# Graph network: neighbour-mixing layers, bucketed edge sums, node update

A Trainium2 kernel in raw Bass, and a series of changes to it. Each change is traced through the code, then its result is given.

`build` runs four phases in order, each with its own queue of work per engine, ordered by semaphores whose counts only rise within a phase. Phase A scatters the 21250 edges into bucketed records, multiplies weight matrices together, and counts edges into an adjacency through one-hot matmuls that accumulate in PSUM. Phase B runs the node layers with matrices split into a high and a low F32R part. Phase C walks 176 edge tiles in groups of four, from features through variance and edge product to sums per bucket, and phase D turns those sums into the node output. SBUF tensors come from context stacks, so buffers allocated after an `early` stack closes lie over the bytes that it used.

## The inputs

The reference program's inputs, by name, type and shape:

~~~text
x: float32 [1250, 512]
src: int32 [21250]
dst: int32 [21250]
edge_attr_4: float32 [21250, 4]
L0_gnn_Ws_self: float32 [3, 512, 512]
L0_gnn_Ws_neigh: float32 [3, 512, 512]
L0_gnn_bs: float32 [3, 512]
L1_gnn_mesh_nfeat: float32 [40962, 512]
L1_gnn_emb_W0: float32 [4, 512]
L1_gnn_emb_b0: float32 [512]
L1_gnn_emb_W1: float32 [512, 512]
L1_gnn_emb_b1: float32 [512]
L1_gnn_emb_g: float32 [512]
L1_gnn_emb_b: float32 [512]
L1_gnn_edge_W0: float32 [1536, 512]
L1_gnn_edge_b0: float32 [512]
L1_gnn_edge_W1: float32 [512, 512]
L1_gnn_edge_b1: float32 [512]
L1_gnn_edge_g: float32 [512]
L1_gnn_edge_beta: float32 [512]
L1_gnn_node_W0: float32 [1024, 512]
L1_gnn_node_b0: float32 [512]
L1_gnn_node_W1: float32 [512, 512]
L1_gnn_node_b1: float32 [512]
L1_gnn_node_g: float32 [512]
L1_gnn_node_beta: float32 [512]
~~~

## The kernel

This version passes the check below. Parts that the changes do not touch are left out, as marked.

~~~python
from contextlib import ExitStack
import concourse.bass as bass
from concourse import mybir
F32 = mybir.dt.float32
F32R = mybir.dt.float32r
BF16 = mybir.dt.bfloat16
I32 = mybir.dt.int32
I16 = mybir.dt.int16
ALU = mybir.AluOpType
ACT = mybir.ActivationFunctionType
AX = mybir.AxisListType
ds = bass.ds
P = 128
N = 1250
E = 21250
D = 512
A4 = 4
KC = D // P
NB = 10
NPB = N // NB
EP, EC = 125, E // 125
TILES = (E + NB * P) // P
REC = 8
F_DST, F_SRC, F_DSTG, F_ATTR = 0, 1, 2, 3
STK = 32
EPS = 1e-5
SCAT = 17
GROUP = 4
GROUPS = TILES // GROUP
SQUARE_BLOCKS = (slice(0, 3), slice(1, 4), slice(2, 4), slice(0, 4, 3))
# ... lines 31 to 38 left out
class Chain:
    def __init__(self, engine, sem):
        self.engine, self.sem, self.n = engine, sem, 0
    def after(self, ins):
        self.n += 1
        ins.then_inc(self.sem, 1)
        self.engine.wait_ge(self.sem, self.n)
def rows(vector):
    return vector.rearrange("(a n) -> a n", a=1)
def columns(vector):
    return vector.rearrange("(k p) -> p k", p=P)
def chunked(matrix):
    return matrix.rearrange("(k p) n -> p k n", p=P)
def phase_a(nc, ctx, t, scratch, keep):
    def sb(name, shape, dt=F32):
        return ctx.enter_context(nc.sbuf_tensor("a_" + name, shape, dt))
    def sem(name):
        semaphores.append(nc.alloc_semaphore("a_" + name))
        return semaphores[-1]
    semaphores = []
    bank = [ctx.enter_context(nc.psum_tensor(f"a_bank{i}", [P, 512], F32)) for i in range(8)]
# ... lines 60 to 84 left out
    jobs_out = [sb(f"jobs_out{i}", [P, D]) for i in range(2)]
    rows_out = [sb(f"rows_out{i}", [1, D]) for i in range(2)]
    mesh = [sb(f"mesh{i}", [NPB, D]) for i in range(2)]
    mesh_t = [sb(f"mesh_t{i}", [P, KC, P]) for i in range(2)]
    mesh_out = [sb(f"mesh_out{i}", [NPB, D]) for i in range(2)]
    src_grid, dst_grid = sb("src_grid", [P, NB * P], I16), sb("dst_grid", [P, P], I16)
    ones16, zeros16 = sb("ones16", [P, 2], BF16), sb("zeros16", [P, 512], BF16)
    with ExitStack() as early:
        w1 = [early.enter_context(nc.sbuf_tensor(f"a_w1_{i}", [P, KC, D], F32)) for i in range(2)]
    hot_src = [sb(f"hot_src{i}", [P, NB * P], BF16) for i in range(GROUP)]
    hot_dst = [sb(f"hot_dst{i}", [P, P], BF16) for i in range(GROUP)]
    k, recs = keep, keep["recs"]
    edges_in, weights_in, vecs_in = sem("edges_in"), sem("weights_in"), sem("vecs_in")
    pool_const, dve_const = sem("pool_const"), sem("dve_const")
    pads_out, dve_chain = sem("pads_out"), sem("dve_chain")
    totals_ok, totals_mm, rows_ok, tables_ok = (sem(n) for n in ("totals_ok", "totals_mm", "rows_ok", "tables_ok"))
    staged, tick = sem("staged"), sem("tick")
    scattered = [sem(f"scattered{i}") for i in range(2)]
# ... lines 103 to 107 left out
    job_out = [sem(f"job_out{i}") for i in range(2)]
    mesh_in = [sem(f"mesh_in{i}") for i in range(2)]
    mesh_stored = [sem(f"mesh_stored{i}") for i in range(2)]
    mesh_turned, mesh_t_ok, mesh_mm, mesh_ok = (sem(n) for n in ("mesh_turned", "mesh_t_ok", "mesh_mm", "mesh_ok"))
    hot_ok, count_mm, counts_out = sem("hot_ok"), sem("count_mm"), sem("counts_out")
    counts_copied, wiped = sem("counts_copied"), sem("wiped")
    gate = [sem(f"gate{i}") for i in range(2)]
    def open_gates(engine, u):
        engine.wait_ge(tables_ok, 1)
        with engine.Fori(0, TILES // 2) as i:
            engine.wait_ge(wiped, engine.value_load(k["tile_bucket1"][0:1, ds(2 * i + u, 1)], min_val=1, max_val=NB))
            engine.sem_inc(gate[u], 1)
    matrices = [("square1", w1t[0], w1t[0]), ("fold_edge", w1gt[0], w0a), ("square2", w1t[1], w1t[1]),
                ("fold_node1", w1gt[0], wnb), ("fold_node2", w1gt[1], wnb)]
    vectors = [("lin1", cols[0][:, 0], w1t[0]), ("fold_edge_b", cols[0][:, 1], w0a), ("lin2", cols[1][:, 0], w1t[1]),
               ("edge_shift", cols[0][:, 2], w0a), ("node_r1", cols[0][:, 1], wnb),
               ("node_r2", cols[1][:, 1], wnb), ("node_count", shift_sum, wnb)]
    NJ = len(matrices) * KC
    ctx.callback(nc.all_engine_barrier)
    ctx.callback(lambda: nc.clear_and_free_semaphores(semaphores))
    block = ctx.enter_context(nc.Block())
    @block.sync
    def _(sp):
        sp.dma_start(dst_i[:], t["dst"].rearrange("(p j) -> p j", p=EP)).then_inc(edges_in, 16)
        sp.dma_start(src_i[:], t["src"].rearrange("(p j) -> p j", p=EP)).then_inc(edges_in, 16)
        sp.dma_start(attr_in[:], t["edge_attr_4"].rearrange("(p j) a -> p (j a)", p=EP)).then_inc(edges_in, 16)
        sp.wait_ge(dve_const, 3)
        sp.dma_start(scratch["records"].rearrange("(p t) f -> p (t f)", p=P), pads[:]).then_inc(pads_out, 16)
        sp.dma_start(w1[0][:], chunked(t["L1_gnn_emb_W1"])).then_inc(weights_in, 16)
        sp.dma_start(w1[1][:], chunked(t["L1_gnn_edge_W1"])).then_inc(weights_in, 16)
        sp.dma_start(w0a[:], chunked(t["L1_gnn_edge_W0"][0:D, :])).then_inc(weights_in, 16)
        sp.dma_start(w0b[:], chunked(t["L1_gnn_edge_W0"][D:2 * D, :])).then_inc(weights_in, 16)
        sp.dma_start(wnb[:], chunked(t["L1_gnn_node_W0"][D:2 * D, :])).then_inc(weights_in, 16)
        for i, names in enumerate((("emb_b1", "emb_g", "emb_b"), ("edge_b1", "edge_g", "edge_beta"))):
            for j, name in enumerate(names):
                sp.dma_start(vecs[i][:, j, :], columns(t["L1_gnn_" + name]),
                             allow_slow_non_contiguous=True).then_inc(vecs_in, 16)
        for n in range(2):
            sp.dma_start(mesh[n][:], t["L1_gnn_mesh_nfeat"][n * NPB:(n + 1) * NPB, :]).then_inc(mesh_in[n], 16)
        sp.dma_start(k["h"][:], t["x"].rearrange("(b p) d -> p b d", p=NPB)).then_inc(next_in, 16)
        sp.dma_start(k["w0"][:], chunked(t["L0_gnn_Ws_self"][0])).then_inc(next_in, 16)
        sp.dma_start(k["w1"][:], chunked(t["L0_gnn_Ws_neigh"][0])).then_inc(next_in, 16)
        for j in range(NJ):
            name, i = matrices[j // KC][0], j % KC
            sp.wait_ge(job_out_ok, j + 1)
            sp.dma_start(scratch[name][i * P:(i + 1) * P, :], jobs_out[j % 2][:]).then_inc(job_out[j % 2], 16)
        for r in range(len(vectors)):
            sp.wait_ge(row_out_ok, r + 1)
            sp.dma_start(rows(scratch[vectors[r][0]]), rows_out[r % 2][:]).then_inc(job_out[r % 2], 16)
        with sp.Fori(0, NB // 2 - 1) as i:
            for u in range(2):
                sp.wait_ge(mesh_turned, 2 * i + u + 1)
                sp.dma_start(mesh[u][:], t["L1_gnn_mesh_nfeat"][ds((2 * i + 2 + u) * NPB, NPB), :]).then_inc(mesh_in[u], 16)
            for u in range(2):
                sp.wait_ge(mesh_ok, 2 * i + u + 1)
                sp.dma_start(scratch["mesh_table"][ds((2 * i + u) * NPB, NPB), :], mesh_out[u][:]).then_inc(mesh_stored[u], 16)
        for u in range(2):
            n = NB - 2 + u
            sp.wait_ge(mesh_ok, n + 1)
            sp.dma_start(scratch["mesh_table"][n * NPB:(n + 1) * NPB, :], mesh_out[u][:]).then_inc(mesh_stored[u], 16)
        for u in range(2):
            sp.wait_ge(scattered[u], 16 * EC // 2)
        sp.dma_start(recs[:], scratch["records"].rearrange("(p t) f -> p t f", p=P)).then_inc(recs_in, 16)
        for u in range(2):
            sp.wait_ge(job_out[u], 16 * (NJ // 2) + 16 * ((len(vectors) + 1 - u) // 2))
            sp.wait_ge(mesh_stored[u], 16 * NB // 2)
        sp.wait_ge(next_in, 48)
        open_gates(sp, 0)
    @block.gpsimd
    def _(pool):
        pool.iota(dst_grid[:], [[1, P]], base=0, channel_multiplier=0).then_inc(pool_const, 1)
        pool.iota(src_grid[:], [[NPB, NB], [1, P]], base=0, channel_multiplier=0).then_inc(pool_const, 1)
        pool.iota(tile_no[:], [[1, TILES + 1]], base=0, channel_multiplier=0,
                  allow_small_or_imprecise_dtypes=True).then_inc(pool_const, 1)
        pool.iota(k["grid"][:], [[1, P]], base=0, channel_multiplier=0,
                  allow_small_or_imprecise_dtypes=True).then_inc(pool_const, 1)
        pool.wait_ge(dve_const, 2)
        pool.affine_select(out=k["ident"][:], in_=k["ident"][:], compare_op=ALU.not_equal, fill=1.0, base=0,
                           pattern=[[-1, P]], channel_multiplier=1).then_inc(pool_const, 1)
        pool.affine_select(out=before[:], in_=before[:], compare_op=ALU.is_gt, fill=0.0, base=0,
                           pattern=[[1, P]], channel_multiplier=-1).then_inc(pool_const, 1)
        def stage(u, j, fixed):
            at = slice((2 * j + u) * SCAT, (2 * j + u + 1) * SCAT) if fixed else ds((2 * j + u) * SCAT, SCAT)
            if not fixed:
                pool.wait_ge(scattered[u], j * (16 * SCAT))
                pool.sem_inc(tick, 1)
            pool.tensor_copy(stage_row[u][:], row_i[:, at]).then_inc(staged, 1)
            pool.tensor_copy(stage_rec[u][:], record[:, at, :]).then_inc(staged, 1)
            pool.wait_ge(staged, (2 * j + u + 1) * 2)
            if not fixed:
                pool.sem_inc(tick, 1)
            for c in range(SCAT):
                pool.indirect_dma_start(scratch["records"], bass.IndirectOffsetOnAxis(ap=stage_row[u][:, c:c + 1], axis=0),
                                        stage_rec[u][:, c, :], None).then_inc(scattered[u], 16)
        pool.wait_ge(pads_out, 16)
        pool.wait_ge(rows_ok, 1)
        for u in range(2):
            stage(u, 0, True)
        with pool.Fori(1, EC // (2 * SCAT)) as j:
            for u in range(2):
                stage(u, j, False)
        open_gates(pool, 1)
    @block.vector
    def _(dve):
        chain = Chain(dve, dve_chain)
        dve.memset(k["ident"][:], 0.0).then_inc(dve_const, 1)
        dve.memset(before[:], 1.0).then_inc(dve_const, 1)
        chain.after(dve.memset(pads[:], 0.0))
        dve.memset(pads[:].rearrange("p (t f) -> p t f", f=REC)[:, :, F_DST:F_DST + 1], -1.0).then_inc(dve_const, 1)
        dve.memset(ones[:], 1.0).then_inc(dve_const, 1)
        dve.memset(ones16[:], 1.0).then_inc(dve_const, 1)
        dve.memset(zeros16[:], 0.0).then_inc(dve_const, 1)
        dve.memset(zero[:], 0.0)
        dve.memset(record[:, :, F_ATTR + A4:], 0.0)
# ... lines 222 to 374 left out
    def _(pe):
# ... lines 376 to 405 left out
        for r in range(len(vectors)):
# ... lines 407 to 413 left out
            last.then_inc(job_mm, 1)
        def turn(n, u, fixed):
            pe.wait_ge(mesh_in[u], 16 if fixed else (n - u) * 8 + 16)
            if not fixed:
                pe.wait_ge(mesh_t_ok, n - 1)
            for c in range(KC):
                last = pe.transpose(bank[4 + u][:, c * P:c * P + NPB], mesh[u][:, c * P:(c + 1) * P], k["ident"][0:NPB, 0:NPB])
            last.then_inc(mesh_turned, 1)
        def multiply(n, u, fixed):
            pe.wait_ge(mesh_t_ok, n + 1)
            if not fixed:
# ... lines 425 to 438 left out
        pe.wait_ge(dve_const, 7)
        pe.wait_ge(row_out_ok, len(vectors))
        pe.wait_ge(tables_ok, 1)
        for b in range(4):
            pe.matmul(bank[b][:], zeros16[:, 0:P], zeros16[:], start=True, stop=False, skip_group_check=True)
        def count(n, u, fixed):
            pe.wait_ge(hot_ok, n + 1)
            pe.wait_ge(gate[u % 2], n // 2 + 1 if fixed else (n - u % 2 + 2) // 2)
            for s in range(NB):
                pe.matmul(bank[s // 4][:, (s % 4) * P:(s % 4 + 1) * P], hot_src[u][:, s * P:(s + 1) * P], hot_dst[u][:],
                          start=False, stop=False, skip_group_check=True)
            pe.matmul(bank[3][:, 0:2], hot_dst[u][:], ones16[:], start=False, stop=False,
                      skip_group_check=True).then_inc(count_mm, 1)
        pe.sem_inc(wiped, 1)
        for u in range(GROUP):
            count(u, u, True)
        with pe.Fori(1, GROUPS) as i:
            for u in range(GROUP):
                count(GROUP * i + u, u, False)
def need(engine, sem, value):
    if not isinstance(value, int) or value > 0:
        engine.wait_ge(sem, value)
def pairs(engine, body):
    body(0)
    with engine.Fori(1, NB // 2 - 1) as i:
        body(i)
    body(NB // 2 - 1)
def tile_of(tensor, n):
    return tensor[:, n, :] if isinstance(n, int) else tensor[:, ds(n, 1), :].rearrange("p a b -> p (a b)")
def node_rows(matrix, n):
    return matrix[n * NPB:(n + 1) * NPB, :] if isinstance(n, int) else matrix[ds(n * NPB, NPB), :]
LAYERS = 3
EXACT = 4096
def phase_b(nc, ctx, t, scratch, keep):
    def sb(name, shape, dt=F32):
        return ctx.enter_context(nc.sbuf_tensor("b_" + name, shape, dt))
    def sem(name):
        return ctx.enter_context(nc.semaphore("b_" + name))
    bank = [ctx.enter_context(nc.psum_tensor(f"b_bank{i}", [P, 512], F32)) for i in range(8)]
# ... lines 478 to 512 left out
    PASSES = LAYERS + 1
    def column(tensor, n):
        return tensor[:, n:n + 1] if isinstance(n, int) else tensor[:, ds(n, 1)]
# ... lines 516 to 519 left out
    def _(sp):
        for q in range(PASSES):
            if q:
                sp.wait_ge(w_split, q)
                for i in range(2):
                    sp.dma_start(w[i][:], chunked(weights[q][i])).then_inc(w_in, 16)
            if q < LAYERS:
                if q:
                    sp.wait_ge(self_ok, NB * q)
                sp.dma_start(bias[0][:], rows(t["L0_gnn_bs"][q]).broadcast_to([NPB, D])).then_inc(bias_in, 16)
        sp.wait_ge(self_ok, NB * LAYERS)
        sp.dma_start(bias[0][:], rows(t["L1_gnn_node_b0"]).broadcast_to([NPB, D])).then_inc(bias_in, 16)
        sp.dma_start(bias[1][:], rows(t["L1_gnn_edge_b0"]).broadcast_to([NPB, D])).then_inc(bias_in, 16)
        sp.dma_start(bias2[:], rows(scratch["edge_shift"]).broadcast_to([NPB, D])).then_inc(bias_in, 16)
        def residual(i):
            for u in range(2):
                n = 2 * i + u
                need(sp, res_ok, n - 1)
                sp.dma_start(x[u][:], node_rows(t["x"], n)).then_inc(x_in[u], 16)
            for u in range(2):
                n = 2 * i + u
                sp.wait_ge(h_ok, NB * (LAYERS - 1) + n + 1)
                sp.dma_start(node_rows(scratch["x1"], n), tile_of(h, n)).then_inc(x1_stored[u], 16)
        pairs(sp, residual)
        def results(i):
            for u in range(2):
                n = 2 * i + u
                sp.wait_ge(u_lo_ok, NB * LAYERS + n + 1)
                sp.dma_start(node_rows(scratch["node_own"], n), out[u][:, 0, :]).then_inc(stored[u], 16)
                sp.dma_start(node_rows(scratch["dst_table"], n), out[u][:, 1, :]).then_inc(stored[u], 16)
        pairs(sp, results)
        for u in range(2):
            sp.wait_ge(x1_stored[u], 16 * NB // 2)
            sp.wait_ge(stored[u], 32 * NB // 2)
    @block.gpsimd
    def _(pool):
        for q in range(1, PASSES):
            pool.wait_ge(w_in, 32 * q)
            pool.wait_ge(prod_mm, NB * q)
            for i in range(2):
                pool.tensor_copy(w_hi[i][:], w[i][:]).then_inc(split_step, 1)
            pool.wait_ge(split_step, 2 * q)
            pool.tensor_tensor(w_lo[0][:], w[0][:], w_hi[0][:].bitcast(F32), ALU.subtract)
            pool.tensor_tensor(w_lo[1][:], w[1][:], w_hi[1][:].bitcast(F32), ALU.subtract).then_inc(w_split, 1)
        def deviation(i):
            for u in range(2):
                n = 2 * i + u
                pool.wait_ge(var_ok, n + 1)
                pool.sem_inc(tick, 1)
                pool.tensor_tensor(dev[u][:, 1:2], dev[u][:, 0:1], k["half"][0:NPB, :], ALU.pow).then_inc(dev_ok, 1)
        pairs(pool, deviation)
    @block.vector
    def _(dve):
# ... lines 573 to 579 left out
        def low(g, u):
            dve.wait_ge(ht_hi_ok, g + 1)
            need(dve, prod_mm, g - 1)
            dve.tensor_tensor(ht_lo[u][:, :, 0:NPB], spread(turn_bank[u]), ht_hi[u][:, :, 0:NPB].bitcast(F32),
                              ALU.subtract).then_inc(ht_lo_ok, 1)
        for q in range(PASSES):
            def evacuate(i, q=q):
                for u in range(2):
# ... lines 588 to 592 left out
                    if q < LAYERS:
                        dve.tensor_tensor(tile_of(h, n), self_bank[u][0:NPB, :], bias[0][:], ALU.add).then_inc(self_ok, 1)
                        dve.wait_ge(u_hi_ok, g + 1)
                        dve.tensor_tensor(tile_of(u_lo, n), neigh_bank[u][0:NPB, :], tile_of(u_hi, n).bitcast(F32),
                                          ALU.subtract).then_inc(u_lo_ok, 1)
                    else:
                        if not (isinstance(n, int) and n < 2):
                            dve.wait_ge(stored[u], (n - u) * 16)
                        dve.tensor_tensor(out[u][:, 0, :], self_bank[u][0:NPB, :], bias[0][:], ALU.add)
                        dve.tensor_tensor(out[u][:, 1, :], neigh_bank[u][0:NPB, :], bias[1][:], ALU.add).then_inc(u_lo_ok, 1)
            dve.wait_ge(bias_in, 16 * (q + 1) if q < LAYERS else 16 * (q + 3))
            if q == LAYERS:
                chain.after(dve.tensor_tensor(bias[1][:], bias[1][:], bias2[:], ALU.add))
# ... lines 606 to 610 left out
            def rest(n, u, q=q):
# ... lines 612 to 614 left out
                dve.tensor_tensor(a_lo[u][:], tile_of(k["adj"], n)[0:NPB, :], a_hi[u][:].bitcast(F32),
                                  ALU.subtract).then_inc(a_lo_ok, 1)
            def mix(i, q=q):
                for u in range(2):
                    n = 2 * i + u
                    g = NB * q + n
                    if not (isinstance(n, int) and n == NB - 1):
                        rest(n + 1, 1 - u)
                    else:
                        low(g + 1, 0)
                    dve.wait_ge(sum_mm, g + 1)
                    need(dve, h_ok, g - 1)
                    dve.scalar_tensor_tensor(out=mixed[u][:], in0=sum_bank[u][0:NPB, :], scalar=column(inv_degree, n),
                                             in1=tile_of(h, n), op0=ALU.mult, op1=ALU.add).then_inc(mixed_ok, 1)
                if q < LAYERS - 1:
                    return
                for u in range(2):
                    n = 2 * i + u
# ... lines 633 to 645 left out
                for u in range(2):
                    n = 2 * i + u
                    dve.wait_ge(dev_ok, n + 1)
                    dve.tensor_scalar(tile_of(h, n), mixed[u][:], moments[u][:, 0:1], dev[u][:, 1:2],
                                      ALU.subtract, ALU.mult).then_inc(h_ok, 1)
            rest(0, 0)
            if q == 0:
# ... lines 653 to 661 left out
    def _(act):
        def copy_h(q, n, u):
            g = NB * q + n
            if q:
                act.wait_ge(h_ok, NB * (q - 1) + n + 1)
            need(act, turned, g - 1)
            act.activation(hc[u][:], tile_of(h, n), ACT.Copy).then_inc(hc_ok, 1)
        def convert(q, n, u):
            need(act, sum_mm, NB * q + n - 1)
            act.activation(a_hi[u][:], tile_of(k["adj"], n)[0:NPB, :], ACT.Copy).then_inc(a_hi_ok, 1)
        def high(g, u):
            act.wait_ge(turned, g + 1)
# ... lines 674 to 763 left out
def phase_c(nc, ctx, t, scratch, keep):
    def sb(name, shape, dt=F32):
        return ctx.enter_context(nc.sbuf_tensor("c_" + name, shape, dt))
    def sem(name):
        return ctx.enter_context(nc.semaphore("c_" + name))
    def psum(name, width=512):
        return ctx.enter_context(nc.psum_tensor("c_" + name, [P, 512], F32))
# ... lines 771 to 786 left out
    from_src = [sb(f"from_src{i}", [P, D]) for i in range(4)]
    from_dst = [sb(f"from_dst{i}", [P, D]) for i in range(4)]
    pt_f = [sb(f"pt_f{i}", [P, KC, P]) for i in range(2)]
    pt_hi = [sb(f"pt_hi{i}", [P, KC, P], F32R) for i in range(2)]
    pt_lo = [sb(f"pt_lo{i}", [P, KC, P], F32R) for i in range(2)]
    p = [sb(f"p{i}", [P, D]) for i in range(2)]
    hot = [sb(f"hot{i}", [P, P], F32R) for i in range(4)]
    var = [sb(f"var{i}", [P, 4]) for i in range(4)]
    dev = [sb(f"dev{i}", [P, 4]) for i in range(4)]
    with ExitStack() as early:
        def sb_early(name, shape, dt=F32):
            return early.enter_context(nc.sbuf_tensor("c_" + name, shape, dt))
        staging = [sb_early(f"staging{i}", [P, KC, D]) for i in range(3)]
        w0_f, w0_hi, w0_lo = sb_early("w0_f", [A4 + 1, D]), sb_early("w0_hi", [A4 + 1, D], F32R), sb_early("w0_lo", [A4 + 1, D], F32R)
    h = [sb(f"h{i}", [P, D]) for i in range(2)]
    ht_hi = [sb(f"ht_hi{i}", [P, KC, P], F32R) for i in range(2)]
    ht_lo = [sb(f"ht_lo{i}", [P, KC, P], F32R) for i in range(2)]
    rp_hi = [sb(f"rp_hi{i}", [P, D], F32R) for i in range(4)]
    rp_lo = [sb(f"rp_lo{i}", [P, D], F32R) for i in range(4)]
    rh_hi = [sb(f"rh_hi{i}", [P, D], F32R) for i in range(2)]
    rh_lo = [sb(f"rh_lo{i}", [P, D], F32R) for i in range(2)]
    k = keep
    mat_in = [sem(f"mat_in{i}") for i in range(3)]
    small_in, split_ok, mat_hi_ok = sem("small_in"), sem("split_ok"), sem("mat_hi_ok")
    opened = sem("opened")
    rows_split, placed, set_up, tick, w0_zero = sem("rows_split"), sem("placed"), sem("set_up"), sem("tick"), sem("w0_zero")
    attr_hi_ok, stack_ok, stack_turned, attr_t_ok = (sem(n) for n in ("attr_hi_ok", "stack_ok", "stack_turned", "attr_t_ok"))
    pt_mm, p_mm, pt_hi_ok, pt_f_ok, p_ok, pt_lo_ok = (sem(n) for n in ("pt_mm", "p_mm", "pt_hi_ok", "pt_f_ok", "p_ok", "pt_lo_ok"))
    var1_mm, var1_ok, bound1_ok, dev1_ok = (sem(n) for n in ("var1_mm", "var1_ok", "bound1_ok", "dev1_ok"))
    at_ok, added_ok, edge_mm, z_ok, h_ok = (sem(n) for n in ("at_ok", "added_ok", "edge_mm", "z_ok", "h_ok"))
# ... lines 817 to 823 left out
    sums_mm, sums_read, sums_left = sem("sums_mm"), sem("sums_read"), sem("sums_left")
    def steps(engine, step):
        for u in range(GROUP):
            step(0, u)
        with engine.Fori(1, GROUPS - 1) as i:
            for u in range(GROUP):
                step(i, u)
        for u in range(GROUP):
            step(GROUPS - 1, u)
    def at(tensor, n, width=1):
        return tensor[:, n:n + width] if isinstance(n, int) else tensor[:, ds(n, width)]
    def exists(n):
        return not isinstance(n, int) or 0 <= n < TILES
    block = ctx.enter_context(nc.Block())
    @block.sync
    def _(sp):
        sp.dma_start(w0_f[0:A4, :], t["L1_gnn_emb_W0"]).then_inc(small_in, 16)
        sp.dma_start(w0_f[A4:A4 + 1, :], rows(t["L1_gnn_emb_b0"])).then_inc(small_in, 16)
        sp.dma_start(staging[0][:], chunked(scratch[mats[0]])).then_inc(mat_in[0], 16)
        for i, name in enumerate(biases):
            sp.dma_start(bias[:, i, :], rows(scratch[name]).broadcast_to([P, D])).then_inc(bias_in, 16)
        sp.wait_ge(rows_split, 2)
        sp.wait_ge(w0_zero, 1)
        for j in range(GROUP):
            base = STK * j
            sp.dma_start(w0[base:base + 5, :].bitcast(F32), w0_hi[:].bitcast(F32)).then_inc(placed, 16)
            sp.dma_start(w0[base + 5:base + 10, :].bitcast(F32), w0_lo[:].bitcast(F32)).then_inc(placed, 16)
            sp.dma_start(w0[base + 10:base + 14, :].bitcast(F32), w0_hi[0:A4, :].bitcast(F32)).then_inc(placed, 16)
        for i in (1, 2):
            sp.dma_start(staging[i][:], chunked(scratch[mats[i]])).then_inc(mat_in[i], 16)
    @block.gpsimd
    def _(pool):
        def build_stack(g):
            rec = k["recs"][:, g * GROUP:(g + 1) * GROUP, :] if isinstance(g, int) else k["recs"][:, ds(g * GROUP, GROUP), :]
            attr = rec[:, :, F_ATTR:F_ATTR + A4]
            if not isinstance(g, int) or g:
# ... lines 860 to 865 left out
            pool.tensor_copy(stack[:, :, 5:5 + A4], attr_hi[:].bitcast(F32))
            pool.tensor_tensor(stack[:, :, 10:10 + A4], attr, attr_hi[:].bitcast(F32), ALU.subtract).then_inc(stack_ok, 1)
        def gather(n, u):
            if not isinstance(n, int) or n >= 4:
                pool.wait_ge(h_ok, n - 3)
                pool.sem_inc(tick, 1)
            pool.tensor_copy(at_nodes[u][:], node_at[:, n, :] if isinstance(n, int)
                             else node_at[:, ds(n, 1), :].rearrange("p a b -> p (a b)")).then_inc(at_ok, 1)
            pool.wait_ge(at_ok, n + 1)
            pool.sem_inc(tick, 1)
# ... lines 876 to 903 left out
        steps(pool, step)
        pool.wait_ge(bound2_ok, TILES)
        pool.tensor_tensor(dev[3][:, 1:2], var[3][:, 3:4], k["half"][:], ALU.pow).then_inc(dev2_ok, 1)
    @block.vector
    def _(dve):
# ... lines 909 to 916 left out
        dve.memset(w0[:].bitcast(F32), 0.0).then_inc(w0_zero, 1)
        dve.wait_ge(w0_zero, 1)
        dve.memset(stack[:, :, A4:A4 + 1], 1.0)
        dve.memset(stack[:, :, 2 * A4 + 1:2 * A4 + 2], 1.0).then_inc(set_up, 1)
        dve.wait_ge(rows_split, 1)
        dve.tensor_tensor(w0_lo[:], w0_f[:], w0_hi[:].bitcast(F32), ALU.subtract).then_inc(rows_split, 1)
        def split(i):
            dve.wait_ge(mat_hi_ok, i + 1)
            dve.tensor_tensor(m_lo[i][:], staging[i][:], m_hi[i][:].bitcast(F32), ALU.subtract).then_inc(split_ok, 1)
        def low_p(n, u):
            dve.wait_ge(pt_f_ok, n + 1)
            need(dve, edge_mm, n - 1)
            dve.tensor_tensor(pt_lo[u % 2][:], pt_f[u % 2][:], pt_hi[u % 2][:].bitcast(F32), ALU.subtract).then_inc(pt_lo_ok, 1)
        def low_rh(n, u):
            dve.wait_ge(rh_hi_ok, n + 1)
            need(dve, sums_mm, n - 1)
            dve.scalar_tensor_tensor(out=rh_lo[u % 2][:], in0=h[u % 2][:], scalar=dev[u][:, 1:2], in1=rh_hi[u % 2][:].bitcast(F32),
                                     op0=ALU.mult, op1=ALU.subtract).then_inc(rh_lo_ok, 1)
            dve.tensor_scalar(hot[u][:], k["grid"][:], at(dst_in, n), None, ALU.is_equal).then_inc(hot_ok, 1)
        def leave(n):
# ... lines 937 to 954 left out
        def low_ht(n, u):
            dve.wait_ge(ht_hi_ok, n + 1)
            need(dve, var2_mm, n - 1)
            dve.tensor_tensor(ht_lo[u % 2][:], turn_bank[:].rearrange("p (k n) -> p k n", k=KC), ht_hi[u % 2][:].bitcast(F32),
                              ALU.subtract).then_inc(ht_lo_ok, 1)
        def step(i, u):
            n = GROUP * i + u
# ... lines 962 to 976 left out
            dve.scalar_tensor_tensor(out=rp_lo[u][:], in0=p[u % 2][:], scalar=dev[u][:, 0:1], in1=rp_hi[u][:].bitcast(F32),
                                     op0=ALU.mult, op1=ALU.subtract).then_inc(rp_lo_ok, 1)
            dve.wait_ge(edge_mm, n + 1)
            dve.wait_ge(added_ok, n + 1)
            dve.scalar_tensor_tensor(out=from_src[u][:], in0=edge_bank[:], scalar=dev[u][:, 0:1], in1=from_src[u][:],
                                     op0=ALU.mult, op1=ALU.add).then_inc(z_ok, 1)
            if exists(n - 1):
                variance2(n - 1, (u - 1) % 4)
        low_p(0, 0)
        for i in range(3):
            split(i)
        steps(dve, step)
        last = TILES - 1
        low_ht(last, 3)
        leave(last - 2)
        low_rh(last - 1, 2)
        variance2(last, 3)
        leave(last - 1)
        low_rh(last, 3)
        leave(last)
    @block.scalar
    def _(act):
        act.wait_ge(small_in, 32)
        act.activation(w0_hi[:], w0_f[:], ACT.Copy).then_inc(rows_split, 1)
        def turn_out(g):
            act.wait_ge(stack_turned, g + 1)
            act.activation(attr_t[:], turn_bank[:, 0:P], ACT.Copy).then_inc(attr_t_ok, 1)
        def hidden(n, u):
            act.wait_ge(pt_mm, n + 1)
            need(act, pt_lo_ok, n - 1)
            need(act, edge_mm, n - 1)
            act.activation(pt_hi[u % 2][:], feat_bank[:].rearrange("p (k n) -> p k n", k=KC), ACT.Silu).then_inc(pt_hi_ok, 1)
            act.activation(pt_f[u % 2][:], feat_bank[:].rearrange("p (k n) -> p k n", k=KC), ACT.Silu).then_inc(pt_f_ok, 1)
        def hidden_rows(n, u):
            act.wait_ge(p_mm, n + 1)
            need(act, rp_lo_ok, n - 1)
            act.activation(p[u % 2][:], feat_bank[:], ACT.Silu).then_inc(p_ok, 1)
        def high_rh(n, u):
            act.wait_ge(dev2_ok, n + 1)
            need(act, sums_mm, n - 1)
            act.activation(rh_hi[u % 2][:], h[u % 2][:], ACT.Copy, scale=dev[u][:, 1:2]).then_inc(rh_hi_ok, 1)
        def high_ht(n, u):
            act.wait_ge(h_turned, n + 1)
            need(act, var2_mm, n - 1)
            act.activation(ht_hi[u % 2][:], turn_bank[:].rearrange("p (k n) -> p k n", k=KC), ACT.Copy).then_inc(ht_hi_ok, 1)
        def bias_into(bank, m, bank_set):
            act.activation(bank[:], bias[:, m, :], ACT.Copy).then_inc(bank_set, 1)
        def step(i, u):
            n = GROUP * i + u
# ... lines 1026 to 1042 left out
            need(act, sums_mm, n - 3)
            act.activation(rp_hi[u][:], p[u % 2][:], ACT.Copy, scale=dev[u][:, 0:1]).then_inc(rp_hi_ok, 1)
            act.wait_ge(z_ok, n + 1)
            need(act, rh_lo_ok, n - 1)
            need(act, h_turned, n - 1)
            act.activation(h[u % 2][:], from_src[u][:], ACT.Silu).then_inc(h_ok, 1)
            if exists(n + 1):
                bias_into(edge_bank, 1, edge_set)
        turn_out(0)
        hidden(0, 0)
        hidden_rows(0, 0)
        act.wait_ge(bias_in, 48)
        act.wait_ge(opened, 1)
        bias_into(var1_bank, 0, var1_set)
        bias_into(edge_bank, 1, edge_set)
        for i in range(3):
            act.wait_ge(mat_in[i], 16)
            act.activation(m_hi[i][:], staging[i][:], ACT.Copy).then_inc(mat_hi_ok, 1)
        steps(act, step)
        last = TILES - 1
        act.wait_ge(var2_ok, last)
        bias_into(var2_bank, 2, var2_set)
        high_ht(last, 3)
        high_rh(last - 1, 2)
        high_rh(last, 3)
    @block.tensor
    def _(pe):
# ... lines 1070 to 1072 left out
        def features(n, u):
            need(pe, p_ok, n)
            part = slice(STK * u, STK * (u + 1))
            for c in range(KC):
                last = pe.matmul(feat_bank[:, c * P:(c + 1) * P], w0[part, c * P:(c + 1) * P], attr_t[part, :],
                                 start=True, stop=True, skip_group_check=True)
            last.then_inc(pt_mm, 1)
        def feature_rows(n, u):
            pe.wait_ge(pt_f_ok, n + 1)
            part = slice(STK * u, STK * (u + 1))
            pe.matmul(feat_bank[:], attr_t[part, :], w0[part, :], start=True, stop=True).then_inc(p_mm, 1)
# ... lines 1084 to 1091 left out
        def turn_h(n, u):
            pe.wait_ge(h_ok, n + 1)
            need(pe, ht_lo_ok, n)
            for c in range(KC):
                last = pe.transpose(turn_bank[:, c * P:(c + 1) * P], h[u % 2][:, c * P:(c + 1) * P], k["ident"][:])
            last.then_inc(h_turned, 1)
        def variance2(n, u):
            pe.wait_ge(ht_lo_ok, n + 1)
            pe.wait_ge(var2_set, n + 1)
            square(var2_bank, (ht_hi[u % 2], ht_lo[u % 2]), 2).then_inc(var2_mm, 1)
        def sums(n, u):
            pe.wait_ge(rp_lo_ok, n + 1)
            pe.wait_ge(hot_ok, n + 1)
            pe.wait_ge(sums_left, pe.value_load(at(k["tile_bucket1"][0:1, :], n), min_val=1, max_val=NB))
            for bank, part in ((sum_p_bank, rp_hi[u]), (sum_p_bank, rp_lo[u]), (sum_h_bank, rh_hi[u % 2]), (sum_h_bank, rh_lo[u % 2])):
                pe.matmul(bank[:], hot[u][:], part[:], start=False, stop=False, skip_group_check=True)
            pe.matmul(sum_r_bank[:, 0:4], hot[u][:].bitcast(F32), dev[u][:], start=False, stop=False,
                      skip_group_check=True).then_inc(sums_mm, 1)
        def step(i, u):
            n = GROUP * i + u
            if u == GROUP - 1 and exists(n + 1):
                pe.wait_ge(attr_t_ok, i + 2)
            if exists(n + 1):
                features(n + 1, (u + 1) % 4)
            if isinstance(n, int) and n == 0:
                pe.wait_ge(split_ok, 1)
            pe.wait_ge(pt_lo_ok, n + 1)
            pe.wait_ge(var1_set, n + 1)
            square(var1_bank, (pt_hi[u % 2], pt_lo[u % 2]), 0).then_inc(var1_mm, 1)
            if exists(n + 1):
                feature_rows(n + 1, (u + 1) % 4)
            if exists(n - 1):
                turn_h(n - 1, (u - 1) % 4)
            pe.wait_ge(edge_set, n + 1)
            if isinstance(n, int) and n == 0:
                pe.wait_ge(split_ok, 3)
            for c in range(KC):
                left = (pt_hi[u % 2][:, c, :], pt_lo[u % 2][:, c, :])
                pe.matmul(edge_bank[:], left[0], m_hi[1][:, c, :], start=False, stop=False, skip_group_check=True)
                pe.matmul(edge_bank[:], left[0], m_lo[1][:, c, :], start=False, stop=False, skip_group_check=True)
                last = pe.matmul(edge_bank[:], left[1], m_hi[1][:, c, :], start=False, stop=(c == KC - 1), skip_group_check=True)
            last.then_inc(edge_mm, 1)
# ... lines 1134 to 1143 left out
        pe.sem_inc(sums_left, 1)
        pe.wait_ge(placed, 16 * 3 * GROUP)
        turn_stack(0)
        pe.wait_ge(attr_t_ok, 1)
        features(0, 0)
        feature_rows(0, 0)
        steps(pe, step)
        last = TILES - 1
        turn_h(last, 3)
        sums(last - 1, 2)
        variance2(last, 3)
        sums(last, 3)
def phase_d(nc, ctx, t, scratch, keep, out_dram):
    def sb(name, shape, dt=F32):
        return ctx.enter_context(nc.sbuf_tensor("d_" + name, shape, dt))
    def sem(name):
        return ctx.enter_context(nc.semaphore("d_" + name))
    def psum(name):
        return ctx.enter_context(nc.psum_tensor("d_" + name, [P, 512], F32))
# ... lines 1163 to 1189 left out
    STEPS = 11
# ... lines 1191 to 1194 left out
    def _(sp):
        for i, m in enumerate(mats):
            sp.dma_start(m_f[i][:], chunked(m)).then_inc(mat_in, 16)
        sp.wait_ge(zeroed, 1)
        for i, name in enumerate(("node_r1", "node_r2", "node_count")):
            sp.dma_start(row_fold[i:i + 1, :], rows(scratch[name])).then_inc(row_in, 16)
        for to, name in ((b1, "node_b1"), (gain, "node_g"), (shift, "node_beta")):
            sp.dma_start(to[:], rows(t["L1_gnn_" + name]).broadcast_to([NPB, D])).then_inc(row_in, 16)
        def tiles(i):
            for u in range(2):
                n = 2 * i + u
                need(sp, final_ok, n - 1)
                sp.dma_start(own[u][:], node_rows(scratch["node_own"], n)).then_inc(tile_in[u], 16)
                sp.dma_start(x1[u][:], node_rows(scratch["x1"], n)).then_inc(tile_in[u], 16)
            for u in range(2):
                n = 2 * i + u
                sp.wait_ge(final_ok, n + 1)
                sp.dma_start(node_rows(out_dram, n), final[u][:]).then_inc(stored[u], 16)
        pairs(sp, tiles)
        for u in range(2):
            sp.wait_ge(stored[u], 16 * NB // 2)
    @block.gpsimd
    def _(pool):
        pool.memset(row_fold[:], 0.0).then_inc(zeroed, 1)
        def tiles(i):
            for u in range(2):
                for norm in range(2):
                    m = 2 * (2 * i + u) + norm
                    pool.wait_ge(var_ok, m + 1)
                    pool.tensor_tensor(dev[:, 1:2], dev[:, 0:1], k["half"][0:NPB, :], ALU.pow).then_inc(dev_ok, 1)
        pairs(pool, tiles)
# ... lines 1226 to 1280 left out
    def _(act):
        for i in range(3):
            act.wait_ge(mat_in, 48)
            act.activation(m_hi[i][:], m_f[i][:], ACT.Copy).then_inc(mat_hi_ok, 1)
        def copy_sums(n, u):
            need(act, turned, 2 * (n - 1))
            need(act, r_turned, n - 1)
            for j, s in enumerate((k["sum_p"], k["sum_h"])):
                act.activation(s_in[j][u][:], tile_of(s, n)[0:NPB, :], ACT.Copy)
            act.activation(r_in[u][:], tile_of(k["sum_r"], n)[0:NPB, :], ACT.Copy).then_inc(copied, 1)
        def high_sums(n):
            need(act, hidden_mm, n)
            for j in range(2):
                act.wait_ge(turned, 2 * n + j + 1)
                act.activation(s_hi[j][:, :, 0:NPB], spread(turn_bank[j]), ACT.Copy).then_inc(s_hi_ok, 1)
        def tiles(i):
            for u in range(2):
                n = 2 * i + u
                last = isinstance(n, int) and n == NB - 1
                if not last:
                    copy_sums(n + 1, 1 - u)
                act.wait_ge(own_ok, n + 1)
                act.activation(hidden[:], own[u][:], ACT.Silu).then_inc(hidden_ok, 1)
                if not last:
                    high_sums(n + 1)
                act.wait_ge(hidden_turned, n + 1)
                need(act, node_mm, n)
                act.activation(nt_hi[:, :, 0:NPB], spread(hturn_bank), ACT.Copy).then_inc(nt_hi_ok, 1)
        copy_sums(0, 0)
        high_sums(0)
        pairs(act, tiles)
    @block.tensor
    def _(pe):
# ... lines 1314 to 1322 left out
        def tiles(i):
            for u in range(2):
# ... lines 1325 to 1346 left out
                product(pe, node_bank[0:NPB, :], (lambda c: nt_hi[:, c, 0:NPB], lambda c: nt_lo[:, c, 0:NPB]),
                        (lambda c: m_hi[2][:, c, :], lambda c: m_lo[2][:, c, :]), range(KC)).then_inc(node_mm, 1)
        turn_sums(0, 0)
        pe.wait_ge(mat_ok, 3)
        pe.wait_ge(row_in, 96)
        pairs(pe, tiles)
SCRATCH = {"records": (P * TILES, REC), "mesh_table": (N, D), "dst_table": (N, D), "x1": (N, D), "node_own": (N, D),
# ... lines 1354 to 1356 left out
KEEP = {"ident": ([P, P], F32), "grid": ([P, P], F32), "half": ([P, 1], F32), "zeros": ([P, 16], F32),
# ... lines 1358 to 1360 left out
KEEP_AB = {"adj": ([P, NB, NB * P], I16), "degree": ([P, NB], F32), "h": ([NPB, NB, D], F32),
           "w0": ([P, KC, D], F32), "w1": ([P, KC, D], F32)}
KEEP_CD = {"sum_p": ([P, NB, D], F32), "sum_h": ([P, NB, D], F32), "sum_r": ([P, NB, 4], F32)}
def build(nc, t, outs):
    with ExitStack() as whole:
        scratch = {n: nc.dram_tensor("s_" + n, list(s), F32, kind="Internal").ap() for n, s in SCRATCH.items()}
        keep = {n: whole.enter_context(nc.sbuf_tensor("k_" + n, s, d)) for n, (s, d) in KEEP.items()}
        with ExitStack() as both:
            keep.update({n: both.enter_context(nc.sbuf_tensor("k_" + n, s, d)) for n, (s, d) in KEEP_AB.items()})
            for phase in (phase_a, phase_b):
                with ExitStack() as ctx:
                    phase(nc, ctx, t, scratch, keep)
        keep.update({n: whole.enter_context(nc.sbuf_tensor("k_" + n, s, d)) for n, (s, d) in KEEP_CD.items()})
        with ExitStack() as ctx:
            phase_c(nc, ctx, t, scratch, keep)
        with ExitStack() as ctx:
            phase_d(nc, ctx, t, scratch, keep, outs[0])
_OUTS = [((N, D), "float32")]
def kernel(**inputs):
    import numpy as _np
    import concourse.bacc as _bacc
    from concourse import mybir as _mybir
    from concourse.bass_utils import run_bass_kernel_spmd as _run
    nc = _bacc.Bacc("TRN2", target_bir_lowering=False, num_devices=1)
    arrays, tensors, outs = {}, {}, []
    for name, a in inputs.items():
        a = _np.ascontiguousarray(a)
        arrays[f"in_{name}_dram"] = a
        tensors[name] = nc.dram_tensor(f"in_{name}_dram", a.shape, _mybir.dt.from_np(a.dtype), kind="ExternalInput").ap()
    for i, (shape, dtype) in enumerate(_OUTS):
        dt = _mybir.dt.from_np(_np.dtype(dtype))
        outs.append(nc.dram_tensor(f"out_{i}_dram", shape, dt, kind="ExternalOutput").ap())
# ... lines 1393 to 1397 left out
~~~

## The check

Each version is built for the chip and then run in the instruction-level simulator with its race detector on. The run must end, and the outputs must be finite and agree with the reference within bounds. A version can fail by a data race (a PSUM bank conflict among them), a semaphore race, a deadlock, NaN or inf, wrong values, a read of memory that it has not written, or a refusal by the build. The simulator fills memory that was never written with NaN and refuses most reads of bytes that still belong to an earlier tile.

## Change 1, to the kernel above

~~~diff
--- before.py
+++ after.py
@@ -1123,8 +1123,6 @@
             if exists(n - 1):
                 turn_h(n - 1, (u - 1) % 4)
             pe.wait_ge(edge_set, n + 1)
-            if isinstance(n, int) and n == 0:
-                pe.wait_ge(split_ok, 3)
             for c in range(KC):
                 left = (pt_hi[u % 2][:, c, :], pt_lo[u % 2][:, c, :])
                 pe.matmul(edge_bank[:], left[0], m_hi[1][:, c, :], start=False, stop=False, skip_group_check=True)
@@ -1147,6 +1145,7 @@
         pe.wait_ge(attr_t_ok, 1)
         features(0, 0)
         feature_rows(0, 0)
+        pe.wait_ge(split_ok, 3)
         steps(pe, step)
         last = TILES - 1
         turn_h(last, 3)
~~~

The tensor engine's wait for `split_ok` to reach 3 moves from the first tile's edge product in `step` to just before `steps(pe, step)`. Two things are to be checked: whether all three `split` calls can finish on the tensor work issued before that wait, and whether every product that reads `m_hi` or `m_lo` starts after those buffers are written.

Ahead of the new wait the tensor queue issues `features(0, 0)` and `feature_rows(0, 0)`, raising `pt_mm` and `p_mm` to 1. `hidden(0, 0)` and `hidden_rows(0, 0)` need just those counts, and `low_p(0, 0)` needs `pt_f_ok` 1, since `need(dve, edge_mm, n - 1)` is empty at n = 0. The kernel above already stopped at `pe.wait_ge(split_ok, 1)` in tile 0, so `opened` is raised ahead of that line. The one call newly held back before it is `features(1, 1)`, which raises `pt_mm` to 2. The loads into `staging[1]` and `staging[2]` wait only for `rows_split` 2 and `w0_zero` 1. All three splits finish without a tile.

Each `split(i)` waits for `mat_hi_ok` at i + 1 and adds 1 to `split_ok`, so 3 means that all six buffers are written. `features` and `feature_rows` read `w0` and `attr_t`. The `square` into `var1_bank`, the `edge_bank` matmuls on `m_hi[1]` and `m_lo[1]`, and `variance2` come in or after `steps(pe, step)`, behind the wait.

Verdict: it passes the check.

Result: the version passed the check.

## Change 2, on top of change 1

~~~diff
--- before.py
+++ after.py
@@ -206,7 +206,6 @@
         with pool.Fori(1, EC // (2 * SCAT)) as j:
             for u in range(2):
                 stage(u, j, False)
-        open_gates(pool, 1)
     @block.vector
     def _(dve):
         chain = Chain(dve, dve_chain)
@@ -443,12 +442,14 @@
             pe.matmul(bank[b][:], zeros16[:, 0:P], zeros16[:], start=True, stop=False, skip_group_check=True)
         def count(n, u, fixed):
             pe.wait_ge(hot_ok, n + 1)
-            pe.wait_ge(gate[u % 2], n // 2 + 1 if fixed else (n - u % 2 + 2) // 2)
+            pe.wait_ge(wiped, pe.value_load(bucket_no[:, n:n + 1] if fixed else bucket_no[:, ds(n, 1)],
+                                            min_val=1, max_val=NB))
             for s in range(NB):
                 pe.matmul(bank[s // 4][:, (s % 4) * P:(s % 4 + 1) * P], hot_src[u][:, s * P:(s + 1) * P], hot_dst[u][:],
                           start=False, stop=False, skip_group_check=True)
             pe.matmul(bank[3][:, 0:2], hot_dst[u][:], ones16[:], start=False, stop=False,
                       skip_group_check=True).then_inc(count_mm, 1)
+        bucket_no = k["tile_bucket1"][0:1, :]
         pe.sem_inc(wiped, 1)
         for u in range(GROUP):
             count(u, u, True)
@@ -790,24 +791,23 @@
     pt_hi = [sb(f"pt_hi{i}", [P, KC, P], F32R) for i in range(2)]
     pt_lo = [sb(f"pt_lo{i}", [P, KC, P], F32R) for i in range(2)]
     p = [sb(f"p{i}", [P, D]) for i in range(2)]
+    h = [sb(f"h{i}", [P, D]) for i in range(2)]
+    ht_hi = [sb(f"ht_hi{i}", [P, KC, P], F32R) for i in range(2)]
+    ht_lo = [sb(f"ht_lo{i}", [P, KC, P], F32R) for i in range(2)]
     hot = [sb(f"hot{i}", [P, P], F32R) for i in range(4)]
     var = [sb(f"var{i}", [P, 4]) for i in range(4)]
     dev = [sb(f"dev{i}", [P, 4]) for i in range(4)]
     with ExitStack() as early:
         def sb_early(name, shape, dt=F32):
             return early.enter_context(nc.sbuf_tensor("c_" + name, shape, dt))
-        staging = [sb_early(f"staging{i}", [P, KC, D]) for i in range(3)]
+        staging = sb_early("staging", [P, KC, D])
         w0_f, w0_hi, w0_lo = sb_early("w0_f", [A4 + 1, D]), sb_early("w0_hi", [A4 + 1, D], F32R), sb_early("w0_lo", [A4 + 1, D], F32R)
-    h = [sb(f"h{i}", [P, D]) for i in range(2)]
-    ht_hi = [sb(f"ht_hi{i}", [P, KC, P], F32R) for i in range(2)]
-    ht_lo = [sb(f"ht_lo{i}", [P, KC, P], F32R) for i in range(2)]
     rp_hi = [sb(f"rp_hi{i}", [P, D], F32R) for i in range(4)]
     rp_lo = [sb(f"rp_lo{i}", [P, D], F32R) for i in range(4)]
     rh_hi = [sb(f"rh_hi{i}", [P, D], F32R) for i in range(2)]
     rh_lo = [sb(f"rh_lo{i}", [P, D], F32R) for i in range(2)]
     k = keep
-    mat_in = [sem(f"mat_in{i}") for i in range(3)]
-    small_in, split_ok, mat_hi_ok = sem("small_in"), sem("split_ok"), sem("mat_hi_ok")
+    mat_in, small_in, split_ok, mat_hi_ok = sem("mat_in"), sem("small_in"), sem("split_ok"), sem("mat_hi_ok")
     opened = sem("opened")
     rows_split, placed, set_up, tick, w0_zero = sem("rows_split"), sem("placed"), sem("set_up"), sem("tick"), sem("w0_zero")
     attr_hi_ok, stack_ok, stack_turned, attr_t_ok = (sem(n) for n in ("attr_hi_ok", "stack_ok", "stack_turned", "attr_t_ok"))
@@ -839,9 +839,9 @@
     def _(sp):
         sp.dma_start(w0_f[0:A4, :], t["L1_gnn_emb_W0"]).then_inc(small_in, 16)
         sp.dma_start(w0_f[A4:A4 + 1, :], rows(t["L1_gnn_emb_b0"])).then_inc(small_in, 16)
-        sp.dma_start(staging[0][:], chunked(scratch[mats[0]])).then_inc(mat_in[0], 16)
         for i, name in enumerate(biases):
             sp.dma_start(bias[:, i, :], rows(scratch[name]).broadcast_to([P, D])).then_inc(bias_in, 16)
+        sp.dma_start(staging[:], chunked(scratch[mats[0]])).then_inc(mat_in, 16)
         sp.wait_ge(rows_split, 2)
         sp.wait_ge(w0_zero, 1)
         for j in range(GROUP):
@@ -850,7 +850,8 @@
             sp.dma_start(w0[base + 5:base + 10, :].bitcast(F32), w0_lo[:].bitcast(F32)).then_inc(placed, 16)
             sp.dma_start(w0[base + 10:base + 14, :].bitcast(F32), w0_hi[0:A4, :].bitcast(F32)).then_inc(placed, 16)
         for i in (1, 2):
-            sp.dma_start(staging[i][:], chunked(scratch[mats[i]])).then_inc(mat_in[i], 16)
+            sp.wait_ge(split_ok, i)
+            sp.dma_start(staging[:], chunked(scratch[mats[i]])).then_inc(mat_in, 16)
     @block.gpsimd
     def _(pool):
         def build_stack(g):
@@ -920,9 +921,9 @@
         dve.memset(stack[:, :, 2 * A4 + 1:2 * A4 + 2], 1.0).then_inc(set_up, 1)
         dve.wait_ge(rows_split, 1)
         dve.tensor_tensor(w0_lo[:], w0_f[:], w0_hi[:].bitcast(F32), ALU.subtract).then_inc(rows_split, 1)
-        def split(i):
+        for i in range(3):
             dve.wait_ge(mat_hi_ok, i + 1)
-            dve.tensor_tensor(m_lo[i][:], staging[i][:], m_hi[i][:].bitcast(F32), ALU.subtract).then_inc(split_ok, 1)
+            dve.tensor_tensor(m_lo[i][:], staging[:], m_hi[i][:].bitcast(F32), ALU.subtract).then_inc(split_ok, 1)
         def low_p(n, u):
             dve.wait_ge(pt_f_ok, n + 1)
             need(dve, edge_mm, n - 1)
@@ -983,8 +984,6 @@
             if exists(n - 1):
                 variance2(n - 1, (u - 1) % 4)
         low_p(0, 0)
-        for i in range(3):
-            split(i)
         steps(dve, step)
         last = TILES - 1
         low_ht(last, 3)
@@ -998,6 +997,9 @@
     def _(act):
         act.wait_ge(small_in, 32)
         act.activation(w0_hi[:], w0_f[:], ACT.Copy).then_inc(rows_split, 1)
+        for i in range(3):
+            act.wait_ge(mat_in, 16 * (i + 1))
+            act.activation(m_hi[i][:], staging[:], ACT.Copy).then_inc(mat_hi_ok, 1)
         def turn_out(g):
             act.wait_ge(stack_turned, g + 1)
             act.activation(attr_t[:], turn_bank[:, 0:P], ACT.Copy).then_inc(attr_t_ok, 1)
@@ -1048,16 +1050,13 @@
             act.activation(h[u % 2][:], from_src[u][:], ACT.Silu).then_inc(h_ok, 1)
             if exists(n + 1):
                 bias_into(edge_bank, 1, edge_set)
-        turn_out(0)
-        hidden(0, 0)
-        hidden_rows(0, 0)
         act.wait_ge(bias_in, 48)
         act.wait_ge(opened, 1)
         bias_into(var1_bank, 0, var1_set)
         bias_into(edge_bank, 1, edge_set)
-        for i in range(3):
-            act.wait_ge(mat_in[i], 16)
-            act.activation(m_hi[i][:], staging[i][:], ACT.Copy).then_inc(mat_hi_ok, 1)
+        turn_out(0)
+        hidden(0, 0)
+        hidden_rows(0, 0)
         steps(act, step)
         last = TILES - 1
         act.wait_ge(var2_ok, last)
@@ -1113,8 +1112,6 @@
                 pe.wait_ge(attr_t_ok, i + 2)
             if exists(n + 1):
                 features(n + 1, (u + 1) % 4)
-            if isinstance(n, int) and n == 0:
-                pe.wait_ge(split_ok, 1)
             pe.wait_ge(pt_lo_ok, n + 1)
             pe.wait_ge(var1_set, n + 1)
             square(var1_bank, (pt_hi[u % 2], pt_lo[u % 2]), 0).then_inc(var1_mm, 1)
~~~

Tensor-side `count` now waits on `wiped` directly, and phase C loads its three matrices through one `staging` buffer, split before the first tile. Two things are to be checked: whether each reload of `staging`, and `rp_hi` placed after it, follows the last read of the previous contents, and whether the new order of `turn_out`, the splits and `opened` leaves no circular wait.

The scalar copy into `m_hi[i]` waits for `mat_in` at 16(i + 1) and raises `mat_hi_ok`. The vector subtraction waits for that, reads `staging` last and raises `split_ok`. `sp.wait_ge(split_ok, i)` holds each reload behind that read, so one load of `staging` is in flight at a time. `staging` takes 8192 bytes a partition, as the four `rp_hi` do. Tile 0's `rp_hi` scales by `dev[u][:, 0:1]`, drawn from `var1_bank`, whose first `square` stands behind `pe.wait_ge(split_ok, 3)`.

The splits follow `w0_hi` and `w0_lo` directly, and the 12 `placed` copies need `rows_split` 2 and `w0_zero` 1, so no tensor work enters. The version it starts from waited for `opened` before splitting and held the tiles behind `split_ok` 3, so `opened` is raised ahead of the tiles; after the `attr_t_ok` wait, `features(0, 0)` and `feature_rows(0, 0)` raise `pt_mm` and `p_mm` and not `opened`, so `opened` does not wait for `turn_out(0)`. `turn_out(0)` then needs only `turn_stack(0)`, which needs `placed` 192.

In `count`, tile n waits for `wiped` at entry n of `tile_bucket1`, the value `open_gates` required before its increment for that tile.

Verdict: it passes the check.

Result: the version passed the check.

## Change 3, on top of change 2

~~~diff
--- before.py
+++ after.py
@@ -111,12 +111,6 @@
     mesh_turned, mesh_t_ok, mesh_mm, mesh_ok = (sem(n) for n in ("mesh_turned", "mesh_t_ok", "mesh_mm", "mesh_ok"))
     hot_ok, count_mm, counts_out = sem("hot_ok"), sem("count_mm"), sem("counts_out")
     counts_copied, wiped = sem("counts_copied"), sem("wiped")
-    gate = [sem(f"gate{i}") for i in range(2)]
-    def open_gates(engine, u):
-        engine.wait_ge(tables_ok, 1)
-        with engine.Fori(0, TILES // 2) as i:
-            engine.wait_ge(wiped, engine.value_load(k["tile_bucket1"][0:1, ds(2 * i + u, 1)], min_val=1, max_val=NB))
-            engine.sem_inc(gate[u], 1)
     matrices = [("square1", w1t[0], w1t[0]), ("fold_edge", w1gt[0], w0a), ("square2", w1t[1], w1t[1]),
                 ("fold_node1", w1gt[0], wnb), ("fold_node2", w1gt[1], wnb)]
     vectors = [("lin1", cols[0][:, 0], w1t[0]), ("fold_edge_b", cols[0][:, 1], w0a), ("lin2", cols[1][:, 0], w1t[1]),
@@ -172,7 +166,6 @@
             sp.wait_ge(job_out[u], 16 * (NJ // 2) + 16 * ((len(vectors) + 1 - u) // 2))
             sp.wait_ge(mesh_stored[u], 16 * NB // 2)
         sp.wait_ge(next_in, 48)
-        open_gates(sp, 0)
     @block.gpsimd
     def _(pool):
         pool.iota(dst_grid[:], [[1, P]], base=0, channel_multiplier=0).then_inc(pool_const, 1)
~~~

The `gate` semaphores, `open_gates` and the sync engine's call to it are deleted. Two things are to be checked: whether the `wiped` wait in `count` alone holds each tile's products until its bucket's banks are ready, and whether the sync engine's remaining waits cover everything phase A must finish before its buffers and semaphores are released.

`count` has two waits per tile: `hot_ok` at n + 1, and `wiped` at entry n of `tile_bucket1`, a value from 1 to 10 loaded after `pe.wait_ge(tables_ok, 1)`. `pe.sem_inc(wiped, 1)` follows the four `start=True` matmuls on the same queue, and the Trainium skill's PSUM page says that matmuls start and complete in program order, so the first bucket adds onto zeroed banks. `gate[0]` received 88 increments, yet neither wait in `count` reads it, and a wait on `wiped` by the sync engine takes nothing from its count.

The sync engine still waits for its stores: `job_out[0]` at 160 + 64 = 224 and `job_out[1]` at 160 + 48 = 208, matching 14 and 13 stores; `mesh_stored[u]` at 80 for five stores each; `next_in` at 48 for three loads. The deleted call waited for `tables_ok` and `wiped`, which the tensor queue also waits for, before `count` and in it through tile 175, and issued no transfer. The `gate` semaphores leave the `semaphores` list with their only user.

Verdict: it passes the check.

Result: the version passed the check.

## Change 4, on top of change 2

~~~diff
--- before.py
+++ after.py
@@ -111,12 +111,6 @@
     mesh_turned, mesh_t_ok, mesh_mm, mesh_ok = (sem(n) for n in ("mesh_turned", "mesh_t_ok", "mesh_mm", "mesh_ok"))
     hot_ok, count_mm, counts_out = sem("hot_ok"), sem("count_mm"), sem("counts_out")
     counts_copied, wiped = sem("counts_copied"), sem("wiped")
-    gate = [sem(f"gate{i}") for i in range(2)]
-    def open_gates(engine, u):
-        engine.wait_ge(tables_ok, 1)
-        with engine.Fori(0, TILES // 2) as i:
-            engine.wait_ge(wiped, engine.value_load(k["tile_bucket1"][0:1, ds(2 * i + u, 1)], min_val=1, max_val=NB))
-            engine.sem_inc(gate[u], 1)
     matrices = [("square1", w1t[0], w1t[0]), ("fold_edge", w1gt[0], w0a), ("square2", w1t[1], w1t[1]),
                 ("fold_node1", w1gt[0], wnb), ("fold_node2", w1gt[1], wnb)]
     vectors = [("lin1", cols[0][:, 0], w1t[0]), ("fold_edge_b", cols[0][:, 1], w0a), ("lin2", cols[1][:, 0], w1t[1]),
@@ -172,7 +166,6 @@
             sp.wait_ge(job_out[u], 16 * (NJ // 2) + 16 * ((len(vectors) + 1 - u) // 2))
             sp.wait_ge(mesh_stored[u], 16 * NB // 2)
         sp.wait_ge(next_in, 48)
-        open_gates(sp, 0)
     @block.gpsimd
     def _(pool):
         pool.iota(dst_grid[:], [[1, P]], base=0, channel_multiplier=0).then_inc(pool_const, 1)
@@ -1120,6 +1113,8 @@
             if exists(n - 1):
                 turn_h(n - 1, (u - 1) % 4)
             pe.wait_ge(edge_set, n + 1)
+            if isinstance(n, int) and n == 0:
+                pe.wait_ge(split_ok, 3)
             for c in range(KC):
                 left = (pt_hi[u % 2][:, c, :], pt_lo[u % 2][:, c, :])
                 pe.matmul(edge_bank[:], left[0], m_hi[1][:, c, :], start=False, stop=False, skip_group_check=True)
@@ -1142,7 +1137,6 @@
         pe.wait_ge(attr_t_ok, 1)
         features(0, 0)
         feature_rows(0, 0)
-        pe.wait_ge(split_ok, 3)
         steps(pe, step)
         last = TILES - 1
         turn_h(last, 3)
~~~

The `gate` semaphores and `open_gates` are deleted, and the tensor engine's wait for `split_ok` to reach 3 moves into tile 0's `step`, before the edge product. Two things are to be checked: whether tile 0's `square` into `var1_bank` reads its split matrix only after `m_hi[0]` and `m_lo[0]` are written, and whether `count` is fully ordered by `hot_ok` and `wiped`.

Tile 0's `square` into `var1_bank` now precedes the `split_ok` wait, but it stands behind `pe.wait_ge(pt_lo_ok, n + 1)`. `pt_lo_ok` 1 comes from `low_p(0, 0)`, which waits for `pt_f_ok` 1 from `hidden(0, 0)`. That call follows the three scalar copies, the last held by `mat_in` 48. The load behind 48 was issued after `sp.wait_ge(split_ok, i)` with i = 2, so `m_lo[0]` and `m_lo[1]` were complete, and with them `m_hi[0]` and `m_hi[1]` through `mat_hi_ok`. The square reads finished data. Tile 0's `rp_hi`, which lies over `staging`, still follows the last split: its scale comes from that square, behind `low_p(0, 0)`, which the vector queue, a strict FIFO by the Trainium skill's PSUM page, issues after all three splits. The edge product adds `split_ok` 3, and the splits need no tensor work, so the wait closes no circle.

`count` reads `hot_src[u]` and `hot_dst[u]` after `hot_ok` n + 1, and `ones16` after `dve_const` 7. Its ten 128-column products fill banks 0, 1 and half of 2, and the degree uses two columns of bank 3; all four banks got a full-width `start=True` matmul before `pe.sem_inc(wiped, 1)`. Bucket changes are held by `wiped` at entry n of `tile_bucket1`. Neither wait involves `gate`, so deleting it removes no edge from `count`.

Verdict: it passes the check.

Result: the version passed the check.
